# A change to a kernel

A Trainium2 kernel in raw Bass. Each change is traced through the code before it is run; then its result is given, and at the end why.

## The inputs

The reference program's inputs, by name, type and shape:

~~~text
x: float32 [32, 128, 256]
ctx_1024: float32 [32, 128, 256]
g_xattn: float32 [1]
g_ffn: float32 [1]
L0_xattn_wq_w: float32 [256, 256]
L0_xattn_wq_b: float32 [256]
L0_xattn_wk_w: float32 [256, 256]
L0_xattn_wk_b: float32 [256]
L0_xattn_wv_w: float32 [256, 256]
L0_xattn_wv_b: float32 [256]
L0_xattn_dense_w: float32 [256, 256]
L0_xattn_dense_b: float32 [256]
L0_ffn_router_w: float32 [256, 14]
L0_ffn_w1: float32 [14, 256, 512]
L0_ffn_b1: float32 [14, 512]
L0_ffn_w2: float32 [14, 512, 256]
L0_ffn_b2: float32 [14, 256]
~~~

## The kernel

This version passes the check below. Parts that the changes do not touch are left out, as marked.

~~~python
from contextlib import ExitStack
import numpy as np
import concourse.bass as bass
from concourse import mybir
P = 128
B = 32
D = 256
DC = D // P
H = 16
DH = D // H
HQ = 4
QUADS = H // HQ
# ... lines 13 to 16 left out
E = 14
F = 512
FC = F // P
TOK = B * P
# ... lines 21 to 25 left out
R = 5
# ... lines 27 to 30 left out
ROW = D + 2
MEAN = D
RSTD = D + 1
NEG = -1.0e9
EPS = 1e-5
NO_TOKEN = TOK
NAMES = E * REGION + IDLE_ROWS
RANK = D
# ... lines 39 to 45 stand in the diff
B2_AT = B1_AT + FC
UPW = B2_AT + D
F32 = mybir.dt.float32
BF16 = mybir.dt.bfloat16
# ... lines 50 to 56 left out
def build_constants():
    p = np.arange(P)[:, None]
    j = np.arange(P)[None, :]
    e = np.arange(E)[None, :]
    blocks = {
        "ident": (p == j),
        "headmask": (p // DH) % HT == np.arange(HT)[None, :],
        "later": np.where((np.arange(RT)[None, :] > p % RT) | (p % RT == RT - 1), NEG, 0.0),
        "rows_of": np.concatenate(
            [np.where(p % RT < RT - 1, j == RT * g + p % RT, j < RT * g) for g in range(P // RT)], axis=1),
        "before": (p < j),
        "first": np.broadcast_to(16.0 - e, (P, E)),
        "next_region": np.broadcast_to(REGION * (e + 1), (P, E)),
        "region": np.broadcast_to(REGION * e, (P, E)),
        "token": P * np.arange(B)[None, :] + p,
    }
    at = 0
    for name, block in blocks.items():
        CONST_COLS[name] = (at, at + block.shape[1])
        at += block.shape[1]
    return np.concatenate([np.asarray(b, dtype=np.float32) for b in blocks.values()], axis=1)
class Batch:
    def __init__(self, i, k):
        self.i, self.k = i, k
        self.n = i * 4 + k
        self.slot = k % 4
        self.par = k % 2
        self.round = i + k // 4
        self.static = isinstance(i, int)
    def ok(self, last=B - 1):
        return not self.static or 0 <= self.n <= last
    def back(self, k):
        return Batch(self.i, self.k - k)
def wait(eng, sem, value):
    if isinstance(value, int) and value <= 0:
        return
    eng.wait_ge(sem, value)
def run_steps(eng, step):
    for t in range(12):
        step(Batch(0, t))
    with eng.Fori(3, B // 4 - 1) as i:
        for j in range(4):
            step(Batch(i, j))
    for t in range(B - 4, B + 2):
        step(Batch(t // 4, t % 4))
def transfers(s, mixed):
# ... lines 103 to 109 stand in the diff
    out_rows = out.rearrange("b s d -> (b s) d")
    with ExitStack() as ctx:
        def sb(name, shape, dt=F32):
            return ctx.enter_context(nc.sbuf_tensor(name, shape, dt))
        def sem(name):
            return ctx.enter_context(nc.semaphore(name))
        w_ring = sb("w_ring", [P, R, UPW])
        W2 = sb("W2", [P, E, FC, D])
        C = sb("C", [P, consts.shape[1]])
# ... lines 119 to 121 left out
        ident = const("ident")
# ... lines 123 to 126 left out
        rows = sb("rows", [P, 4, ROW])
# ... lines 128 to 142 left out
        rank_at = sb("rank_at", [P, 2, E])
        pos_f = sb("pos_f", [P, 2])
        pos = sb("pos", [P, 4], I32)
# ... lines 146 to 156 stand in the diff
        stats2 = sb("stats2", [P, 4, 6])
        guarded2 = sb("guarded2", [P, 4, 1])
        negmax = sb("negmax", [P, 2, H])
# ... lines 160 to 164 left out
        def part(n):
            taken[0] += n
            assert taken[0] <= ARENA, taken
            return arena[:, taken[0] - n:taken[0]]
        wq_sb = part(DC * D).rearrange("p (c n) -> p c n", c=DC)
        wk_sb = part(DC * D).rearrange("p (c n) -> p c n", c=DC)
        wv_sb = part(DC * D).rearrange("p (c n) -> p c n", c=DC)
        xn = part(2 * D).rearrange("p (r d) -> p r d", r=2)
        x_in = part(4 * D).rearrange("p (r d) -> p r d", r=4)
# ... lines 174 to 180 stand in the diff
        resid_bias = part(D)
        x_biased = part(4 * D).rearrange("p (r d) -> p r d", r=4)
        xh_t = part(4 * D).rearrange("p (r c s) -> p r c s", r=4, c=DC)
        q_t = part(2 * D).rearrange("p (r c s) -> p r c s", r=2, c=DC)
        k_t = part(D).rearrange("p (c s) -> p c s", c=DC)
        values = part(4 * H * VB).rearrange("p (r e h w) -> p r e h w", r=4, e=HT, h=HG)
        probs = part(QUADS * HQ * P).rearrange("p (q v k) -> p q v k", q=QUADS, v=HQ)
        probs_t = part(QUADS * HQ * P).rearrange("p (q v s) -> p q v s", q=QUADS, v=HQ)
        rinv_rep = part(D)
        rinv_t = part(D)
# ... lines 191 to 196 stand in the diff
        g_xt = sb("g_xt", [P, 3, DC, P])
        hid_t = sb("hid_t", [P, 3, FC, P])
        g_xn = sb("g_xn", [P, 3, D])
# ... lines 200 to 231 left out
        bank = [ctx.enter_context(nc.psum_tensor(f"bank{k}", [P, 512], F32)) for k in range(8)]
# ... lines 233 to 243 left out
        out_w_loaded = sem("out_w_loaded")
# ... lines 245 to 253 left out
        out_bias_done = sem("out_bias_done")
        router_loaded = sem("router_loaded")
        router_folded = sem("router_folded")
# ... lines 257 to 265 stand in the diff
        logits_ready = sem("logits_ready")
        resid_bias_ready = sem("resid_bias_ready")
        stats_done = sem("stats_done")
# ... lines 269 to 279 left out
        rstd_ready = sem("rstd_ready")
# ... lines 281 to 343 left out
        def _(sp):
            def hold(sem_, value):
                wait(sp, sem_, value)
                if not isinstance(value, int):
                    sp.sem_inc(load_waits, 1)
            def load_x(b):
                hold(x_used, b.n - 3)
                hold(xn_ready, b.n - 3)
                sp.dma_start(x_in[:, b.slot, :], x_view[:, bass.ds(b.n, 1), :]
                             .rearrange("s b d -> s (b d)")).then_inc(x_loaded[b.slot], 16)
            def load_c(b):
                hold(v_done, b.n - 3)
# ... lines 356 to 361 stand in the diff
            def load_names(r, s):
                row = sp.value_load(slot_rows[0:1, bass.ds(s, 1)], min_val=0, max_val=NAMES - P)
                sp.dma_start(slot_names[:, bass.ds(s, 1), :].rearrange("p s o -> p (s o)"), token_names[bass.ds(row, P), :]
                             ).then_inc(names_loaded[r], 16)
            def load_half_names(r, s):
                j = s - FULL
                for at, where in ((0, half_rows), (HALF, fixed_rows)):
                    row = sp.value_load(where[0:1, j:j + 1], min_val=0, max_val=NAMES - HALF)
                    sp.dma_start(slot_names[at:at + HALF, s, :], token_names[bass.ds(row, HALF), :]
                                 ).then_inc(names_loaded[r], 16)
            def load_resident(e, behind=0):
                hold(base_ready, behind)
                sp.dma_start(W1[:, e, :], w1b[e, :, 0:DC * F]).then_inc(resident_loaded[e], 16)
            def load_up(r, s):
                ex = sp.value_load(slot_expert[0:1, bass.ds(s, 1)], min_val=0, max_val=E - 1)
                sp.dma_start(w_ring[:, r, :], w1b[bass.ds(ex, 1), :, :].rearrange("e p n -> (e p) n")
                             ).then_inc(up_loaded[r], 16)
            def step(t):
# ... lines 380 to 385 stand in the diff
                if t.static and 5 <= t.n < 12:
                    for e in (2 * (t.n - 5), 2 * (t.n - 5) + 1):
                        sp.dma_start(W2[:, e, :, :].rearrange("p c n -> p (c n)"), w2[e]).then_inc(experts_loaded, 16)
            load_x(Batch(0, 0))
            sp.dma_start(C[:, 0:FIRST_CONSTS], consts[:, 0:FIRST_CONSTS]).then_inc(ident_loaded, 16)
            sp.dma_start(wq_sb, wq).then_inc(q_w_loaded, 16)
            load_x(Batch(0, 1))
            sp.dma_start(C[:, FIRST_CONSTS:], consts[:, FIRST_CONSTS:]).then_inc(consts_loaded, 16)
# ... lines 394 to 401 stand in the diff
                hold(base_ready, s - R + 1)
                load_up(s % R, s)
            for r in range(4):
# ... lines 405 to 409 left out
            store(batch(27))
# ... lines 411 to 416 left out
            store(batch(28))
# ... lines 418 to 421 left out
            hold(scores_ready, B)
            hold(x_used, B)
            load_resident(0)
            load_resident(1)
            store(batch(29))
# ... lines 427 to 434 left out
            sp.dma_start(b1_sb[:, :], b1).then_inc(b1_loaded, 16)
# ... lines 436 to 454 left out
            for k in range(SLOTS - R, SLOTS):
                sp.wait_ge(out_stored[k % R], 16 * (k // R + 1))
        @block.gpsimd
        def _(pool):
# ... lines 459 to 475 left out
            def hold(sem_, value):
                wait(pool, sem_, value)
                if not isinstance(value, int):
                    pool.sem_inc(pool_waits, 1)
            def guarded(var, safe, counter):
                pool.tensor_scalar(safe, var, EPS, None, ALU.add).then_inc(counter, 1)
            def inverse_std(b, safe, at, counter, done_):
                hold(counter, b.n + 1)
                pool.tensor_tensor(at, safe, half[:, :], ALU.pow).then_inc(done_, 1)
# ... lines 485 to 503 left out
            def fetch(r, s, source=token_rows):
                hold(names_loaded[r], 16 * transfers(s, 2))
                pool.tensor_copy(fetch_idx[:, r:r + 1], slot_names[:, bass.ds(s, 1), 0]).then_inc(fetch_named, 1)
                hold(fetch_named, s + 1)
                pool.indirect_dma_start(
                    out=g_rows[:, r, :], out_offset=None, in_=source,
                    in_offset=bass.IndirectOffsetOnAxis(ap=fetch_idx[:, r:r + 1], axis=0)
                ).then_inc(rows_fetched[r], 16)
            def store(r, s):
                hold(idx_ready, s + 1)
                hold(out_ready, s + 1)
                pool.indirect_dma_start(
                    out=out_rows, out_offset=bass.IndirectOffsetOnAxis(ap=g_name[:, r, 0:1], axis=0),
# ... lines 517 to 522 left out
            def replicate(c):
                hold(rinv_ready, c.n + 1)
                for gr in range(DC):
                    ins = pool.tensor_copy(
                        rinv_rep[:, gr * P:(gr + 1) * P].rearrange("p (j e w) -> p j e w", j=HQ, e=HT),
                        rinv[:, gr * HG:(gr + 1) * HG].rearrange("p (e j o) -> p j e o", j=HQ, o=1)
                        .to_broadcast([P, HQ, HT, DH]))
                ins.then_inc(rinv_rep_ready, 1)
# ... lines 531 to 551 stand in the diff
                hold(logits_centred, h.n + 1)
                pool.tensor_scalar(logits[:, h.slot, :], centred[:, :], rows[:, h.slot, RSTD:ROW], None,
                                   ALU.mult).then_inc(logits_ready, 1)
            def name_pair(g):
                for b in (g.back(1), g):
                    hold(name_stored[b.slot], b.round * 16 + 16)
                    pool.tensor_copy(name[:, b.slot, 0:1],
                                     const("token")[:, bass.ds(b.n, 1)]).then_inc(token_written, 1)
                hold(token_written, g.n + 1)
                hold(pos_ready, g.n + 1)
                hold(weight_ready, g.n + 1)
            def step(t):
                a1, a2, c, h, g = t.back(1), t.back(2), t.back(4), t.back(5), t.back(7)
# ... lines 565 to 573 stand in the diff
                    hold(moments_ready, a1.n + 1)
                    guarded(moments[:, a1.slot, 1:2], rstd[:, a1.slot, 0:1], rstd_step)
                if h.ok():
                    centre(h)
                if a1.ok():
                    inverse_std(a1, rstd[:, a1.slot, 0:1], rstd[:, a1.slot, 1:2], rstd_step, rstd_ready)
                if h.ok():
                    inverse_rows(h)
                if t.static and t.n == 1:
                    blank_out()
                first = a2.static and a2.n == 0
# ... lines 585 to 590 left out
                if t.static and t.n == 33:
# ... lines 592 to 595 left out
                if a2.ok():
                    hold(x_loaded[a2.slot], (a2.round + 1) * 16)
                    hold(x2_ready, a2.n - 3)
                    pool.tensor_tensor(x_biased[:, a2.slot, :], x_in[:, a2.slot, :], resid_bias,
                                       ALU.add).then_inc(x_used, 1)
                if h.ok():
                    finish_logits(h)
                if g.ok() and g.par == 1:
                    name_pair(g)
                    scatter_name(g.back(1))
                    if t.static and t.n == 30:
                        scatter_name(g)
                if g.back(1).ok() and g.par == 0 and not (t.static and t.n == 31):
                    scatter_name(g.back(1))
                if t.static and t.n == 4:
                    pool.wait_ge(consts_loaded, 16)
                    write_blanks()
                if t.static and t.n == 7:
# ... lines 614 to 617 left out
            def names(g):
                name_pair(g)
                scatter_name(g.back(1))
                scatter_name(g)
            def refetch(s):
                hold(base_ready, s - R + 1)
                fetch(s % R, s, early_rows)
# ... lines 625 to 638 stand in the diff
            refetch(5)
            names(batch(29))
            refetch(6)
            refetch(7)
            names(batch(31))
# ... lines 644 to 648 left out
            for r in range(4):
                hold(row_stored[r], 16 * (B // 4))
# ... lines 651 to 657 left out
        def _(act):
            act.dma_start(gate_raw[:, :], gates.to_broadcast([P, 2])).then_inc(gates_loaded, 16)
            act.dma_start(c_in[:, 0, :, :].rearrange("p c s -> p (c s)"), ctxt[:, 0, :]).then_inc(c_loaded[0], 16)
            act.dma_start(wk_sb, wk).then_inc(k_w_loaded, 16)
            act.dma_start(bqk_sb, bqk).then_inc(bqk_loaded, 16)
            act.dma_start(bv_sb, bv).then_inc(small_loaded, 16)
            act.dma_start(bd_rep, bd.to_broadcast([P, D])).then_inc(small_loaded, 16)
            act.dma_start(bd_cols, bd_column).then_inc(small_loaded, 16)
            act.wait_ge(gates_loaded, 16)
            act.activation(gate[:, :], gate_raw[:, :], ACT.Tanh).then_inc(tanh_done, 1)
            def hold(sem_, value):
                wait(act, sem_, value)
                if not isinstance(value, int):
                    act.sem_inc(scalar_waits, 1)
# ... lines 672 to 675 left out
            def load_half(r, s):
# ... lines 677 to 679 left out
                act.dma_start(w_ring[:, r, 0:B2_AT], weights[:, 0:B2_AT]).then_inc(up_loaded[r], 16)
                act.dma_start(w_ring[0:HALF, r, B2_AT:UPW], weights[0:HALF, B2_AT:UPW]).then_inc(up_loaded[r], 16)
                act.dma_start(w_ring[HALF:P, r, B2_AT:UPW], w1b[j, HALF:P, B2_AT:UPW]).then_inc(up_loaded[r], 16)
# ... lines 683 to 716 left out
            def exponentials(b, q):
                act.wait_ge(max_ready, b.n * 4 + (q + 1))
                wait(act, probs_transposed, b.n * 4 + (q - 3))
# ... lines 720 to 724 left out
            def transposed_probs(n, q):
                act.wait_ge(probs_transposed, n.n * 4 + (q + 1))
                wait(act, av_done, n.n)
                act.activation(probs_t[:, q, :, :].rearrange("p v s -> p (v s)"),
                               bank[4 + q % 2][:, :], ACT.Copy).then_inc(probs_t_scalar, 1)
            def transposed_rows(a):
                act.wait_ge(xh_transposed, a.n + 1)
                wait(act, q_done, a.n - 3)
                wait(act, dense_done, a.n - 3)
                act.activation(xh_t[:, a.back(2).slot, :, :].rearrange("p c s -> p (c s)"),
                               bank[6][:, 0:D], ACT.Copy).then_inc(xh_ready, 1)
            def biased_keys(a):
# ... lines 737 to 739 left out
                wait(act, k_masked_ready, a.n)
# ... lines 741 to 744 left out
            def spread_values(b):
                act.wait_ge(v_done, b.n + 1)
                wait(act, av_done, b.n - 3)
# ... lines 748 to 790 left out
        def _(dve):
# ... lines 792 to 796 left out
                dve.tensor_copy(before_bf[:, :], const("before")).then_inc(consts_cast, 1)
# ... lines 798 to 803 left out
            def fold_gate():
                dve.wait_ge(out_bias_done, 1)
                dve.tensor_tensor(resid_bias, bank[5][:, 0:D], bd_rep, ALU.add).then_inc(bv_spread, 1)
                dve.wait_ge(bv_spread, 2)
                dve.tensor_scalar(resid_bias, resid_bias, gate[:, 0:1], None, ALU.mult).then_inc(resid_bias_ready, 1)
                dve.tensor_scalar(wd_sb[:, :, 0:D], wd_sb[:, :, 0:D], gate[:, 0:1], None, ALU.mult).then_inc(wd_scaled, 1)
            def widen_router():
# ... lines 811 to 813 left out
                dve.tensor_copy(rw_sum[:, :], bank[7][:, 32:32 + E]).then_inc(router_wide, 1)
            def keep_router_bias():
                dve.wait_ge(router_bias_done, 1)
                dve.tensor_copy(rw_bias[:, :], bank[7][:, 48:48 + E]).then_inc(router_ready, 1)
# ... lines 818 to 898 left out
            def up(r, s, at=bank[3]):
                dve.wait_ge(gx_transposed, s + 1)
                dve.tensor_copy(g_xt[:, RING[r], :, :].rearrange("p c s -> p (c s)"), at[:, 0:D]).then_inc(gx_ready, 1)
            def norm(r, s):
                dve.wait_ge(rows_fetched[r], s // R * 16 + 16)
                wait(dve, gx_transposed, s - 1)
                dve.tensor_scalar(g_xn[:, RING[r], :], g_rows[:, r, 0:D], g_rows[:, r, MEAN:RSTD], g_rows[:, r, RSTD:ROW],
                                  ALU.subtract, ALU.mult).then_inc(gx_normed, 1)
            def start_out(r, s):
                wait(dve, out_stored[r], s // R * 16)
# ... lines 909 to 912 left out
                dve.scalar_tensor_tensor(g_out[:, r, :], w_ring[:, r, B2_AT:B2_AT + D], g_name[:, r, 1:2].bitcast(F32),
                                         g_rows[:, r, 0:D], ALU.mult, ALU.add).then_inc(base_ready, 1)
            def result(r, s):
                dve.wait_ge(base_ready, s + 1)
                dve.wait_ge(y_done, s + 1)
                dve.scalar_tensor_tensor(g_out[:, r, :], y_bank[r][:, 0:D], g_name[:, r, 1:2].bitcast(F32),
                                         g_out[:, r, :], ALU.mult, ALU.add).then_inc(out_ready, 1)
            def hidden(s):
                j = s - FULL
                dve.wait_ge(half_hid_done, j + 1)
                wait(dve, hid_turned, j - 1)
# ... lines 924 to 947 left out
            def transposed_probs(b, q):
                dve.wait_ge(probs_transposed, b.n * 4 + (q + 1))
                wait(dve, av_done, b.n)
                dve.tensor_copy(probs_t[:, q, :, :].rearrange("p v s -> p (v s)"),
                                bank[4 + q % 2][:, :]).then_inc(probs_t_vector, 1)
            def normed(n):
                dve.wait_ge(rstd_ready, n.n + 1)
                dve.tensor_scalar(xn[:, n.par, :], x_in[:, n.slot, :], moments[:, n.slot, 0:1], rstd[:, n.slot, 1:2],
                                  ALU.subtract, ALU.mult).then_inc(xn_ready, 1)
            def reciprocals():
                dve.tensor_copy(rinv_t, bank[5][:, 0:D]).then_inc(rinv_t_ready, 1)
            def normalise(c):
                dve.wait_ge(rinv_t_ready, c.n + 1)
                dve.wait_ge(av_done, c.n + 1)
                wait(dve, dense_done, c.n)
# ... lines 963 to 978 stand in the diff
                dve.scalar_tensor_tensor(centred[:, :], rw_sum[:, :], rows[:, h.slot, MEAN:RSTD],
                                         summed[:, h.slot, :], ALU.mult, ALU.subtract).then_inc(logits_centred, 1)
                dve.wait_ge(rstd2_ready, h.n + 1)
                dve.wait_ge(logits_centred, h.n + 1)
                dve.tensor_scalar(logits[:, h.slot, :], centred[:, :], rows[:, h.slot, RSTD:ROW], -1.0,
                                  ALU.mult, ALU.mult).then_inc(logits_ready, 1)
            def reciprocal(b):
                dve.wait_ge(probs_ready, b.n * H + H)
                wait(dve, rinv_rep_ready, b.n)
                dve.reciprocal(rinv[:, :], rsum[:, b.par, :]).then_inc(rinv_ready, 1)
            def rank_copy(f):
                dve.wait_ge(onehot_ready, f.n + 1)
                return dve.tensor_tensor(rank_at[:, :, :],
                                        bank[5][:, RANK:RANK + 2 * E].rearrange("p (r e) -> p r e", r=2),
                                        const("region").rearrange("p (o e) -> p o e", o=1)
                                        .to_broadcast([P, 2, E]), ALU.add)
            def close_route(f, mixed):
                base = (f.n - 1) * 4
                dve.wait_ge(exp_logits_ready, f.n + 1)
                dve.tensor_reduce(exp_sum[:, :], exp_logits[:, :, :], axis=AX_X,
                                  op=ALU.add).then_inc(route_step, 1)
                dve.tensor_tensor(pair_seen[:, :], onehot[:, 0, :], onehot[:, 1, :],
                                  ALU.add).then_inc(route_step, 1)
                dve.wait_ge(mixed_ready, mixed)
                dve.tensor_tensor(rank_at[:, :, :], rank_at[:, :, :], onehot[:, :, :],
                                  ALU.mult).then_inc(route_step, 1)
# ... lines 1005 to 1007 left out
                if not (f.static and f.n == B - 1):
                    dve.tensor_tensor(seen[:, :], seen[:, :], pair_seen[:, :], ALU.add).then_inc(seen_ready, 2)
                dve.wait_ge(route_step, base + 7)
                dve.tensor_reduce(pos_f[:, :], rank_at[:, :, :], axis=AX_X,
                                  op=ALU.add).then_inc(pos_summed, 2)
                dve.wait_ge(route_step, base + 8)
                for n in (f.back(1), f):
                    wait(dve, name_stored[n.slot], n.round * 16 + 16)
                dve.tensor_scalar(name[:, f.slot - 1:f.slot + 1, 1].bitcast(F32),
                                  exp_inv[:, :], gate[:, 1:2], None, ALU.mult).then_inc(weight_ready, 2)
                dve.wait_ge(pos_summed, f.n + 1)
                dve.tensor_copy(pos[:, f.slot - 1:f.slot + 1], pos_f[:, :]).then_inc(pos_ready, 2)
            def choose(e):
# ... lines 1021 to 1029 left out
                dve.tensor_tensor(route_order[:, :, :], route_eq[:, :, :],
                                  const("first").rearrange("p (o e) -> p o e", o=1).to_broadcast([P, 2, E]),
                                  ALU.mult).then_inc(route_step, 1)
# ... lines 1033 to 1039 left out
            def row_stats(c):
                dve.wait_ge(x2_ready, c.n + 1)
                dve.bn_stats(stats2[:, c.slot, :], rows[:, c.slot, 0:D]).then_inc(stats2_done, 1)
            def row_moments(c):
                dve.wait_ge(stats2_done, c.n + 1)
                dve.sem_inc(vector_waits, 1)
                dve.bn_aggr(rows[:, c.slot, MEAN:ROW], stats2[:, c.slot, :]).then_inc(moments2_ready, 1)
            def step(t):
# ... lines 1048 to 1059 left out
                if a1.ok():
                    wait(dve, xh_transposed, a1.n - 1)
# ... lines 1062 to 1077 left out
                if t.static and t.n == 30:
# ... lines 1079 to 1081 left out
                if b.static and b.n == 0:
                    keep_router_bias()
                if t.static and t.n == 30:
                    early_tiles(3)
                if a2.ok():
                    if a2.static and a2.n == 0:
                        dve.wait_ge(bqk_loaded, 16)
                    dve.wait_ge(q_done, a2.n + 1)
                    wait(dve, scores_ready, a2.n - 1)
                    for ch in range(DC):
                        ins = dve.tensor_scalar(q_t[:, a2.par, ch, :], bank[6][:, ch * P:(ch + 1) * P],
                                                bqk_sb[:, ch:ch + 1], float(DH) ** -0.5, ALU.add, ALU.mult)
                    ins.then_inc(q_ready, 1)
                    if a2.static and a2.n == 0:
                        cast_constants()
# ... lines 1097 to 1102 stand in the diff
                    early_tiles(4)
                if c.ok():
                    row_stats(c)
                if t.static and t.n == 31:
                    early_tiles(5)
                if a.ok():
                    dve.wait_ge(x_loaded[a.slot], (a.round + 1) * 16)
# ... lines 1110 to 1112 left out
                if t.static and t.n == 31:
# ... lines 1114 to 1118 left out
                if t.static and t.n == 31:
                    early_tiles(7)
                if c.ok():
# ... lines 1122 to 1128 stand in the diff
            dve.memset(t_at, 0.0)
            dve.memset(t_taken, 0.0)
            run_steps(dve, step)
            last = batch(B - 1)
# ... lines 1133 to 1138 left out
            normalise(batch(30))
# ... lines 1140 to 1144 left out
            residual(batch(30), bank[7])
# ... lines 1146 to 1148 left out
            finish_logits(batch(29))
            row_stats(batch(30))
            choose(batch(29))
            row_moments(batch(30))
# ... lines 1153 to 1156 left out
            rank_copy(batch(29)).then_inc(mixed_ready, 1)
# ... lines 1158 to 1210 left out
        def _(pe):
# ... lines 1212 to 1230 left out
            def up(r, s):
                pe.wait_ge(up_loaded[r], 16 * transfers(s, 3))
                pe.wait_ge(gx_ready, s + 1)
                for f in range(FC):
                    for ch in range(DC):
                        at = ch * F + f * P
# ... lines 1237 to 1239 left out
            def down(r, s, ex):
                pe.wait_ge(hid_t_ready, s + 1)
                wait(pe, out_ready, s - 1)
# ... lines 1243 to 1247 left out
            def half_up(s):
                j = s - FULL
                pe.wait_ge(gx_ready, s + 1)
                wait(pe, hidden_ready, j)
# ... lines 1252 to 1323 left out
            def fold_router():
                pe.wait_ge(router_loaded, 16)
                pe.wait_ge(v_raw_ready, 1)
                for half_ in range(DC):
                    for ch in range(DC):
                        pe.matmul(bank[7][:, half_ * E:(half_ + 1) * E], wd_turned_sb[:, ch, half_ * P:(half_ + 1) * P],
                                  rw_sb[:, ch, :], start=(ch == 0), stop=(ch == DC - 1))
                for ch in range(DC):
                    ins = pe.matmul(bank[7][:, 32:32 + E], ones, rw_sb[:, ch, :], start=(ch == 0), stop=(ch == DC - 1))
                ins.then_inc(router_folded, 1)
            def router_bias():
                pe.wait_ge(router_wide, 1)
                for ch in range(DC):
                    pe.matmul(bank[7][:, 48:48 + E], bv_rep[:, ch, :], wd_sb[:, ch, D:WIDE], start=(ch == 0), stop=False)
                for ch in range(DC):
                    ins = pe.matmul(bank[7][:, 48:48 + E], bd_spread[:, ch, :], rw_sb[:, ch, :],
                                    start=False, stop=(ch == DC - 1))
                ins.then_inc(router_bias_done, 1)
            def ranks():
                at = bank[5][:, RANK:RANK + 2 * E]
                pe.matmul(at, before_bf[:, :], onehot[:, :, :].rearrange("p r e -> p (r e)"),
                          start=True, stop=False)
                pe.matmul(at[:, E:2 * E], ones_bf[:, :], onehot[:, 0, :], start=False, stop=False)
                for r in range(2):
                    ins = pe.matmul(at[:, r * E:(r + 1) * E], ones_bf[:, :], seen[:, :],
                                    start=False, stop=(r == 1))
                return ins
            def transpose_reciprocals():
                for ch in range(DC):
# ... lines 1353 to 1366 stand in the diff
                    for half_ in range(DC):
                        for ch in range(DC):
                            ins = pe.matmul(bank[6][:, at + half_ * P:at + (half_ + 1) * P],
# ... lines 1370 to 1372 left out
                if b.static and b.n == 0:
                    pe.wait_ge(out_w_loaded, 16 * 2)
# ... lines 1375 to 1378 left out
                    pe.wait_ge(consts_cast, 1)
                if b.ok():
                    pe.wait_ge(q_ready, b.n + 1)
# ... lines 1382 to 1387 stand in the diff
                    pe.wait_ge(probs_t_vector, c.n * 2 + 2)
                    pe.wait_ge(v_raw_ready, c.n + 2)
                    attend(c)
                if f.ok() and f.par == 1:
                    pe.wait_ge(onehot_ready, f.n + 1)
                    wait(pe, seen_ready, f.n - 1)
                    ranks()
                if t.static and t.n == 30:
                    pe.wait_ge(seen_ready, EARLY_BATCHES)
                    counts(bank[5][:, COUNT:COUNT + E], pair=False)
                if t.static and t.n == 32:
# ... lines 1399 to 1402 left out
                if a.ok():
                    if a.static and a.n == 0:
# ... lines 1405 to 1408 left out
                    projected(0, wq_sb, xh_t[:, t.slot, :, :]).then_inc(q_done, 1)
                if b.static and b.n == 0:
                    fold_router()
                if b.ok():
# ... lines 1413 to 1418 stand in the diff
                    dense(c)
                if b.ok():
                    if b.static and b.n == 0:
                        pe.wait_ge(bv_spread, 2)
                    wait(pe, mixed_ready, t.n - 3)
                    transpose_probs(b, 1)
                if a.ok():
                    if a.static and a.n == 0:
                        pe.wait_ge(v_w_loaded, 16)
                    if a.static and a.n == 1:
                        pe.wait_ge(router_ready, 1)
# ... lines 1430 to 1436 left out
                if a1.ok():
                    if a1.static and a1.n == 0:
# ... lines 1439 to 1441 left out
                    pe.wait_ge(c_loaded[a1.slot], (a1.round + 1) * 16)
                    projected(D, wk_sb, c_in[:, a1.slot, :, :]).then_inc(k_done, 1)
                    if a1.static and a1.n == 0:
# ... lines 1445 to 1461 left out
            pe.wait_ge(q_ready, B)
            pe.wait_ge(k_masked_ready, B)
            pe.wait_ge(x2_ready, 30)
            pe.wait_ge(logits_summed, 30)
# ... lines 1466 to 1470 left out
            pe.wait_ge(v_raw_ready, B)
# ... lines 1472 to 1490 left out
            pe.wait_ge(rinv_rep_ready, B)
            transpose_reciprocals().then_inc(mixed_done, 1)
            pe.wait_ge(x2_ready, 31)
            pe.wait_ge(logits_summed, 31)
# ... lines 1495 to 1497 left out
            pe.wait_ge(attn_ready, B)
# ... lines 1499 to 1505 left out
            pe.wait_ge(onehot_ready, B)
# ... lines 1507 to 1530 left out
def kernel(x, ctx_1024, g_xattn, g_ffn, L0_xattn_wq_w, L0_xattn_wq_b, L0_xattn_wk_w, L0_xattn_wk_b,
           L0_xattn_wv_w, L0_xattn_wv_b, L0_xattn_dense_w, L0_xattn_dense_b, L0_ffn_router_w,
# ... lines 1533 to 1535 left out
    def in_chunks(w):
        return np.asarray(w).reshape(-1, P, w.shape[-1]).transpose(1, 0, 2)
    def column(v):
        return np.asarray(v).reshape(-1, P).T
    def dims(slots):
        return np.concatenate([np.arange(HEAD_OF[q * HQ + j] * DH, (HEAD_OF[q * HQ + j] + 1) * DH) for q, j in slots])
    v_dims = dims([(HT * g + e, j) for e in range(HT) for g in range(DC) for j in range(HQ)])
# ... lines 1543 to 1548 stand in the diff
        "wk": in_chunks(np.asarray(L0_xattn_wk_w).T),
        "wv": in_chunks(np.asarray(L0_xattn_wv_w).T[:, v_dims]),
        "wd": in_chunks(np.asarray(L0_xattn_dense_w).T[out_dims, :]),
        "wd_turned": in_chunks(np.asarray(L0_xattn_dense_w)[:, out_dims]),
        "bqk": np.concatenate([column(L0_xattn_wq_b), column(L0_xattn_wk_b)], axis=1),
# ... lines 1554 to 1560 stand in the diff
            np.broadcast_to(np.asarray(L0_ffn_b2).reshape(E, 1, D), (E, P, D))], axis=2),
        "b1": np.asarray(L0_ffn_b1).reshape(E, FC, P).transpose(2, 0, 1).reshape(P, E * FC),
        "w2": np.asarray(L0_ffn_w2).reshape(E, FC, P, D).transpose(0, 2, 1, 3).reshape(E, P, FC * D),
        "consts": build_constants(),
    }
    arrays = {name: np.ascontiguousarray(a) for name, a in arrays.items()}
# ... lines 1567 to 1569 left out
    out = nc.dram_tensor("out", (B, P, D), F32, kind="ExternalOutput").ap()
    flamingo_kernel(nc, *aps, out)
    r = run_bass_kernel_spmd(nc, [arrays], core_ids=[0])
    return r.results[0]["out"]
~~~

## The check

Each version is built for the chip and then run in the instruction-level simulator with its race detector on. The run must end, and the outputs must be finite and agree with the reference within bounds. A version can fail by a data race, a semaphore race, a deadlock, NaN or inf, wrong values, a read of memory that it has not written, or a refusal by the build. The simulator fills memory that was never written with NaN and refuses most reads of bytes that still belong to an earlier tile.

## Change 1, to the kernel above

~~~diff
--- before.py
+++ after.py
@@ -39,7 +39,9 @@
 COUNT = RANK + 32
 LINES = COUNT + 16
 WIDE = D + E
-XLOGIT = D + 16
+XLOGIT = D + 32
+GROUP = 4
+SPAN = P // GROUP
 ROUND = 1.5 * 2.0 ** 23
 HEAD_OF = [ch * HG + HT * q + v for q in range(QUADS) for ch in range(DC) for v in range(HT)]
 B1_AT = DC * F
@@ -103,7 +105,7 @@
     return sum(1 if u < FULL else mixed for u in range(s % R, s + 1, R))
 def batch(n):
     return Batch(0, n)
-def flamingo_kernel(nc, x, ctxt, gates, wq, wk, wv, wd, wd_turned, bqk, bv, bd, bd_column, rw, w1b, b1, w2, consts, out):
+def flamingo_kernel(nc, x, xt, ctxt, gates, wq, wk, wv, wd, wd_turned, bqk, bv, bd, bd_column, rw, w1b, b1, w2, consts, out):
     token_rows = nc.dram_tensor("token_rows", [TOK + P, ROW], F32, kind="Internal").ap()
     token_names = nc.dram_tensor("token_names", [NAMES, 2], I32, kind="Internal").ap()
     x_view = x.rearrange("b s d -> s b d")
@@ -146,11 +148,11 @@
         name = sb("name", [P, 4, 2], I32)
         stats = sb("stats", [P, 4, 6])
         moments = sb("moments", [P, 4, 2])
-        rstd = sb("rstd", [P, 4, 3])
-        given = sb("given", [P, 4, E])
+        rstd = sb("rstd", [P, 4, 2])
+        x_logits = sb("x_logits", [P, GROUP, E])
+        x_logits_t = sb("x_logits_t", [P, P])
         summed = sb("summed", [P, 4, E])
-        scaled = sb("scaled", [P, E])
-        from_mean = sb("from_mean", [P, 2, E])
+        from_mean = sb("from_mean", [P, E])
         centred = sb("centred", [P, E])
         rw_sum = sb("rw_sum", [P, E])
         rw_bias = sb("rw_bias", [P, E])
@@ -174,7 +176,8 @@
         c_in = part(4 * D).rearrange("p (r c s) -> p r c s", r=4, c=DC)
         k_masked = part(2 * DC * HT * P).rearrange("p (r c v s) -> p r c v s", r=2, c=DC, v=HT)
         wd_sb = part(DC * WIDE).rearrange("p (c n) -> p c n", c=DC)
-        rw_sb = part(DC * E).rearrange("p (c n) -> p c n", c=DC)
+        rw_wide = part(DC * SPAN).rearrange("p (c n) -> p c n", c=DC)
+        rw_sb = rw_wide[:, :, 0:E]
         bqk_sb = part(2 * DC)
         bv_sb = part(DC)
         bd_cols = part(DC)
@@ -191,6 +194,7 @@
         attn_t = part(D)
         W1 = arena[:, 0:E * DC * F].rearrange("p (e n) -> p e n", e=E)
         u_sb = arena[:, E * DC * F:E * DC * F + 2 * F].rearrange("p (r n) -> p r n", r=2)
+        x_t = w_ring[:, R - 1, 0:GROUP * D].rearrange("p (k c s) -> p k c s", k=GROUP, c=DC)
         bd_rep = attn_t
         bv_rep = x_biased[:, 3, :].rearrange("p (c s) -> p c s", c=DC)
         g_rows = sb("g_rows", [P, R, ROW])
@@ -257,9 +261,11 @@
         router_wide = sem("router_wide")
         router_bias_done = sem("router_bias_done")
         router_ready = sem("router_ready")
-        logits_scaled = sem("logits_scaled")
-        given_step = sem("given_step")
-        given_ready = sem("given_ready")
+        xt_loaded = sem("xt_loaded")
+        x_logits_done = sem("x_logits_done")
+        x_logits_kept = sem("x_logits_kept")
+        x_logits_turned = sem("x_logits_turned")
+        x_logits_ready = sem("x_logits_ready")
         centre_ready = sem("centre_ready")
         logits_summed = sem("logits_summed")
         logits_centred = sem("logits_centred")
@@ -356,6 +362,11 @@
                 sp.dma_start(c_in[:, b.slot, :, :].rearrange("p c s -> p (c s)"),
                              ctxt[:, bass.ds(b.n, 1), :].rearrange("p b n -> p (b n)")
                              ).then_inc(c_loaded[b.slot], 16)
+            def load_xt(t):
+                hold(x_logits_done, t.round)
+                sp.dma_start(x_t.rearrange("p k c s -> p (k c s)"),
+                             xt[:, bass.ds(t.round * GROUP, GROUP), :].rearrange("p b n -> p (b n)")
+                             ).then_inc(xt_loaded, 16)
             def store(b):
                 hold(rstd2_ready, b.n + 1)
                 sp.dma_start(token_rows[bass.ds(b.n * P, P), :], rows[:, b.slot, :]).then_inc(row_stored[b.slot], 16)
@@ -380,6 +391,8 @@
                 if t.ok() and not (t.static and t.n < 2):
                     load_x(t)
                     load_c(t)
+                    if t.k % GROUP == 1:
+                        load_xt(t)
                 b = t.back(7)
                 if b.ok():
                     store(b)
@@ -394,8 +407,9 @@
             sp.dma_start(wv_sb, wv).then_inc(v_w_loaded, 16)
             load_c(Batch(0, 1))
             sp.dma_start(wd_sb[:, :, 0:D], wd).then_inc(out_w_loaded, 16)
-            sp.dma_start(rw_sb, rw).then_inc(out_w_loaded, 16)
+            sp.dma_start(rw_wide, rw).then_inc(out_w_loaded, 16)
             sp.dma_start(wd_turned_sb, wd_turned).then_inc(router_loaded, 16)
+            load_xt(Batch(0, 0))
             run_steps(sp, step)
             def next_up(s):
                 hold(hid_t_ready, s - R + 1)
@@ -531,21 +545,13 @@
             def row_scale(h):
                 guarded_rows(h)
                 inverse_rows(h)
-            def given_logits(c):
-                hold(logits_summed, c.n - 3)
-                pool.tensor_tensor(rstd[:, c.slot, 2:3], rstd[:, c.slot, 0:1], rstd[:, c.slot, 1:2], ALU.mult)
-                hold(given_ready, c.n)
-                pool.tensor_scalar(from_mean[:, 0, :], rw_sum[:, :], moments[:, c.slot, 0:1], None,
-                                   ALU.mult).then_inc(given_step, 1)
-                hold(given_step, c.n + 1)
-                pool.tensor_tensor(given[:, c.slot, :], from_mean[:, 0, :], rw_bias[:, :], ALU.add).then_inc(given_ready, 1)
             def centre(h):
-                pool.tensor_scalar(from_mean[:, 1, :], rw_sum[:, :], rows[:, h.slot, MEAN:RSTD], None,
+                pool.tensor_scalar(from_mean[:, :], rw_sum[:, :], rows[:, h.slot, MEAN:RSTD], None,
                                    ALU.mult).then_inc(centre_ready, 1)
             def finish_logits(h):
                 hold(logits_summed, h.n + 1)
                 hold(centre_ready, h.n + 1)
-                pool.tensor_tensor(centred[:, :], summed[:, h.slot, :], from_mean[:, 1, :],
+                pool.tensor_tensor(centred[:, :], summed[:, h.slot, :], from_mean[:, :],
                                    ALU.subtract).then_inc(logits_centred, 1)
                 hold(rstd2_ready, h.n + 1)
                 hold(onehot_ready, h.n - 3)
@@ -565,9 +571,6 @@
                 if c.ok():
                     hold(mixed_done, t.n - 4)
                     replicate(c)
-                    if c.static and c.n == 0:
-                        pool.wait_ge(router_ready, 1)
-                    given_logits(c)
                 if h.ok():
                     guarded_rows(h)
                 if a1.ok():
@@ -625,14 +628,12 @@
             pool.wait_ge(mixed_done, 30)
             replicate(batch(30))
             row_scale(batch(29))
-            given_logits(batch(30))
             fetch(2, 2, early_rows)
             names(batch(27))
             pool.wait_ge(mixed_done, 31)
             replicate(batch(31))
             fetch(3, 3, early_rows)
             row_scale(batch(30))
-            given_logits(batch(31))
             fetch(4, 4, early_rows)
             row_scale(batch(31))
             store(0, 0)
@@ -963,16 +964,26 @@
                 dve.tensor_tensor(attn_t, bank[7][:, 0:D], rinv_t, ALU.mult).then_inc(attn_ready, 1)
             def residual(c, at=bank[0]):
                 dve.wait_ge(dense_done, c.n + 1)
-                dve.wait_ge(given_ready, c.n + 1)
-                dve.scalar_tensor_tensor(scaled[:, :], at[:, XLOGIT:XLOGIT + E], rstd[:, c.slot, 2:3],
-                                         given[:, c.slot, :], ALU.mult, ALU.add).then_inc(logits_scaled, 1)
                 dve.wait_ge(x_used, c.n + 1)
                 wait(dve, row_stored[c.slot], c.round * 16)
                 dve.tensor_tensor(rows[:, c.slot, 0:D], at[:, 0:D], x_biased[:, c.slot, :],
                                   ALU.add).then_inc(x2_ready, 1)
                 wait(dve, logits_ready, c.n - 3)
-                dve.wait_ge(logits_scaled, c.n + 1)
-                dve.tensor_tensor(summed[:, c.slot, :], at[:, D:WIDE], scaled[:, :], ALU.add).then_inc(logits_summed, 1)
+                dve.wait_ge(x_logits_ready, c.round + 1)
+                dve.tensor_tensor(summed[:, c.slot, :], at[:, D:WIDE], x_logits[:, c.slot, :],
+                                  ALU.add).then_inc(logits_summed, 1)
+            def keep_x_logits(t):
+                dve.wait_ge(x_logits_done, t.round + 1)
+                dve.tensor_copy(x_logits_t[:, :], bank[0][:, XLOGIT:XLOGIT + P]).then_inc(x_logits_kept, 1)
+            def biased_x_logits(t):
+                if t.static and t.n == 3:
+                    dve.wait_ge(router_ready, 1)
+                dve.wait_ge(x_logits_turned, t.round + 1)
+                wait(dve, logits_summed, t.n - 3)
+                dve.tensor_tensor(x_logits[:, :, :],
+                                  bank[0][:, XLOGIT:XLOGIT + P].rearrange("p (k e) -> p k e", k=GROUP)[:, :, 0:E],
+                                  rw_bias[:, :].rearrange("p (o e) -> p o e", o=1).to_broadcast([P, GROUP, E]),
+                                  ALU.add).then_inc(x_logits_ready, 1)
             def finish_logits(h):
                 dve.wait_ge(logits_ready, h.n)
                 dve.wait_ge(logits_summed, h.n + 1)
@@ -1097,6 +1108,10 @@
                         fold_gate()
                 if c.ok():
                     residual(c)
+                if t.ok() and t.k % GROUP == 2:
+                    keep_x_logits(t)
+                if t.ok() and t.k % GROUP == 3:
+                    biased_x_logits(t)
                 if b.ok():
                     transposed_probs(b, 1)
                 if t.static and t.n == 31:
@@ -1122,7 +1137,7 @@
                     row_moments(c)
                 if a.ok():
                     dve.wait_ge(stats_done, a.n + 1)
-                    wait(dve, given_ready, a.n - 3)
+                    wait(dve, rstd_ready, a.n - 3)
                     dve.sem_inc(vector_waits, 1)
                     dve.bn_aggr(moments[:, a.slot, :], stats[:, a.slot, :]).then_inc(moments_ready, 1)
             dve.memset(t_one, 1.0)
@@ -1353,14 +1368,20 @@
                     ins = pe.transpose(bank[5][:, ch * P:(ch + 1) * P], rinv_rep[:, ch * P:(ch + 1) * P], ident)
                 return ins
             def dense(c, at=bank[0]):
-                for ch in range(DC):
-                    pe.matmul(at[:, XLOGIT:XLOGIT + E], xh_t[:, c.back(2).slot, ch, :], rw_sb[:, ch, :],
-                              start=(ch == 0), stop=(ch == DC - 1))
                 pe.wait_ge(attn_ready, c.n + 1)
                 for ch in range(DC):
                     ins = pe.matmul(at[:, 0:WIDE], attn_t[:, ch * P:(ch + 1) * P], wd_sb[:, ch, :],
                                     start=(ch == 0), stop=(ch == DC - 1))
                 ins.then_inc(dense_done, 1)
+            def multiply_x_logits(t):
+                pe.wait_ge(xt_loaded, (t.round + 1) * 16)
+                for ch in range(DC):
+                    for k in range(GROUP):
+                        ins = pe.matmul(bank[0][SPAN * k:SPAN * (k + 1), XLOGIT:XLOGIT + P], rw_wide[:, ch, :],
+                                        x_t[:, k, ch, :], start=(ch == 0), stop=(ch == DC - 1))
+                ins.then_inc(x_logits_done, 1)
+            def turn_x_logits():
+                pe.transpose(bank[0][:, XLOGIT:XLOGIT + P], x_logits_t[:, :], ident).then_inc(x_logits_turned, 1)
             def step(t):
                 a1, a, b, c, f = (t.back(k) for k in (1, 2, 3, 4, 6))
                 def projected(at, w, src):
@@ -1382,6 +1403,10 @@
                     pe.wait_ge(k_masked_ready, b.n + 1)
                     wait(pe, x2_ready, b.n - 1)
                     wait(pe, logits_summed, b.n - 1)
+                    if t.k % GROUP == 3:
+                        pe.wait_ge(x_logits_kept, t.round + 1)
+                    if t.k % GROUP == 0:
+                        wait(pe, x_logits_ready, t.round)
                     scores(b)
                 if c.ok():
                     pe.wait_ge(probs_t_scalar, c.n * 2 + 2)
@@ -1413,6 +1438,12 @@
                     transpose_probs(b, 0)
                 if b.static and b.n == 0:
                     router_bias()
+                if t.ok() and t.k % GROUP == 2:
+                    if t.static and t.n == 2:
+                        pe.wait_ge(out_w_loaded, 16 * 2)
+                    multiply_x_logits(t)
+                if t.ok() and t.k % GROUP == 3:
+                    turn_x_logits()
                 if c.ok():
                     if c.static and c.n == 0:
                         pe.wait_ge(wd_scaled, 1)
@@ -1543,6 +1574,7 @@
     out_dims = dims([(HT * g + e, j) for g in range(DC) for j in range(HQ) for e in range(HT)])
     arrays = {
         "x": x,
+        "xt": np.asarray(x).reshape(B, P, DC, P).transpose(3, 0, 2, 1).reshape(P, B, DC * P),
         "ctxt": np.asarray(ctx_1024).reshape(B, P, DC, P).transpose(3, 0, 2, 1).reshape(P, B, DC * P),
         "gates": np.concatenate([np.asarray(g_xattn), np.asarray(g_ffn)]).reshape(1, 2),
         "wq": in_chunks(np.asarray(L0_xattn_wq_w).T),
@@ -1554,7 +1586,7 @@
         "bv": column(np.asarray(L0_xattn_wv_b)[out_dims]),
         "bd": np.asarray(L0_xattn_dense_b).reshape(1, D),
         "bd_column": column(L0_xattn_dense_b),
-        "rw": in_chunks(L0_ffn_router_w),
+        "rw": np.pad(in_chunks(L0_ffn_router_w), ((0, 0), (0, 0), (0, SPAN - E))),
         "w1b": np.concatenate([
             np.asarray(L0_ffn_w1).reshape(E, DC, P, F).transpose(0, 2, 1, 3).reshape(E, P, DC * F),
             np.asarray(L0_ffn_b1).reshape(E, FC, P).transpose(0, 2, 1),
~~~

### Trace

1. Inventory, in the diff's order.
 - Constants: XLOGIT becomes 288, GROUP = 4, SPAN = 32.
 - Signature and arrays: new input `xt` after `x`; `rw` padded to 32 columns.
 - SBUF: `given`, `scaled`, the third `rstd` column and one `from_mean` row go. `x_logits` [128,4,14] and `x_logits_t` [128,128] come. `rw_wide` replaces `rw_sb` in the arena, and `x_t` aliases w_ring slot 4.
 - Semaphores: three removed, five added.
 - SP: `load_xt`, called once before the loop and then in steps with k % 4 == 1.
 - Pool: `given_logits` removed, with its wait on router_ready.
 - DVE: `residual` reads x_logits; `keep_x_logits`, `biased_x_logits` added; bn_aggr now waits on rstd_ready.
 - PE: `dense` loses its XLOGIT matmuls; `multiply_x_logits`, `turn_x_logits` and two waits before `scores(b)` added.

2. Shapes. `bank[0][:, 288:416]` fits 512 columns and is disjoint from dense's 0:270. `x_t` takes 4*256 = 1024 floats of UPW = 1024+4+256 = 1284. HEAD_OF gives HT = 2. The arena grows by 2*32-2*14 = 36 floats against an assert on ARENA; ARENA and VB are left out, so no sum can be formed. Elsewhere SBUF grows about 384 bytes.

3. Arithmetic. `xt` is [dim in chunk, batch, chunk*token], so `x_t[:, k, ch, :]` is x of batch 4r+k, transposed. With `rw_wide[:, ch, :]` stationary, output partition 32k+e, column s holds x@rw. The transpose gives row s, column 32k+e, and the `[:, :, 0:E]` view picks the experts. The old term was xhat@rw*std + mean*sum(rw) + bias, which equals x@rw + bias. Values agree. The pad columns are zeros, so no unwritten bytes enter x_logits_t.

4. Do the interleaved accumulations spoil one another? The loop runs ch=0 for k=0..3, then ch=1. Each output is 32 partitions at 0/32/64/96. The Trainium skill's PSUM page says a starting matmul clears bits over the bank times the quadrants it writes, and that groups in different quadrants are independent. Each group's start hits only its own quadrant. The TensorE page also allows column tiles at these partitions. The later dense with start clears bits but not data, after both ch are complete.

5. SP trips. The pre-loop load is round 0. At t=5, round 1, `hold(x_logits_done, 1)`; t=9, round 2; in the loop j=1, n=13..25, round i=3..6; t=29, round 7. That is eight loads. At t=33 `t.ok()` is false. PE waits `(t.round + 1) * 16` at t=2,6,...,30: 16 to 128. Only one load is outstanding, since each next one waits for the multiply that consumed its predecessor, so xt_loaded cannot be met by mixed increments. x_t's write-after-read is covered by the same hold.

6. Bank 0, first trips. PE t=2: b=-1, so no scores precede; multiply follows `out_w_loaded` 32. DVE keeps after x_logits_done 1. PE t=3: `scores(0)` waits x_logits_kept 1. Then transpose_probs(0,0), router_bias, then turn writes bank 0. Could ACT or DVE still read scores there? The old dense wrote bank 0 at this same point behind the same transpose_probs call, whose own lines are left out. Its printed counterpart, `max_ready` in exponentials, orders the max before the exp. At t=4 `wait(pe, x_logits_ready, t.round)` is 1, met by biased at t=3.

7. Bank 0, middle trips. At t=6 PE issues multiply, then dense(2); DVE does residual(2) after dense_done 3, then keep. At t=7 PE issues turn, then dense(3); DVE residual(3) waits dense_done 4, then biased reads. So the new DVE reads follow every PE write of that step. PE's next write is scores at t+1, behind x2_ready, logits_summed and the new wait. No collision. At t=32, round 8: x_logits_ready reaches 8 at t=31.

8. x_logits reuse. biased(7) overwrites all four entries after `logits_summed >= 4`, and residual(3) came just before on DVE. residual(4) at t=8 wants x_logits_ready 2. In the loop c = Batch(i, j-4), round i-1, so the value is i; biased ran in step 4i-1. Batches 28..31 want 8, ready at t=31. x_logits_t: keep(6) waits multiply(6), which PE completes after turn(3); matmuls complete in program order per the TensorE page.

9. Cycle at start? DVE's `fold_gate`, before keep(2), waits out_bias_done. PE's scores(0) at t=3 now waits keep. The out-bias matmul must then precede scores(0) on PE. The block `if b.static and b.n == 0` with `out_w_loaded` stands before scores; its inner four lines are left out, so its increment is unseen, but its position and the out_w wait fit. DVE's wait for router_ready at t=3 comes after `keep_router_bias` in the same step, and PE's router_bias precedes turn.

10. Removed pool waits. router_ready had also ordered pool's reads of rw_sum and its write of x_biased slot 3, which `bv_rep` shares and PE router_bias reads at t=3. Is that write at pool t=5 now loose? Before it in that step stands `hold(mixed_done, t.n - 4)`, value 1. Batch 0's mixed_done needs pool's replicate(0) at t=4, and PE's reciprocal transpose for it comes at c=0, after router_bias. PE router_bias itself waited router_wide, so rw_sum is ordered too before centre(0) at t=5.

11. given_ready waits. Moments slot a-4 is read by pool's guarded; `rstd_ready >= a.n - 3` follows inverse_std, which follows rstd_step. DVE's normed read precedes, and `wait(dve, xh_transposed, a1.n - 1)` earlier in the step covers it. Row statistics: row_moments(c) overwrites MEAN and RSTD that centre(c-4) and finish_logits(c-4) read; residual's `wait(dve, logits_ready, c.n - 3)` still covers it. xh_t's remaining reader is the q projection, with the act waits unchanged.

12. w_ring slot 4 at the end. SP's step issues no load_up, and load_up takes an expert number from slot_expert; early_tiles(4) to (7) run at DVE t=31, after keep(30) waited x_logits_done 8. The exact write of slot_expert and wd_turned_sb's home are left out; nothing printed puts either in conflict.

13. Operand rules: biased takes one PSUM input and an SBUF broadcast; Pool gains no PSUM access.

14. Weighing: no fault follows from printed lines. The riskiest access is turn_x_logits and its read sharing bank 0 with scores and dense; `wait(pe, x_logits_ready, t.round)` and residual's dense_done wait close it. Residual doubt lies in ARENA and the hidden out-bias lines. A pass is expected.

Verdict before the run: it passes the check (chance of passing: 82 in 100).

### Result

The version passed the check. It also gave the right result on a Trainium2 chip.

## Why change 1 passed

A near version failed with a data race:

~~~text
RaceCondition: Single-core race (core 0)
READ(rw_bias) without proper synchronization with prior op WRITE(rw_bias) which is DVE instruction #31, but this READ is only synchronized with DVE instructions through #28.
Prior Instruction I-4393 : DVE TensorCopy wait:S[router_bias_done]>=1 out=[dt.float32@rw_bias_set:[[14, 128], [1, 14]]] in=[dt.float32@bank7_set+48:[[512, 128], [1, 14]]]  update:S[router_ready]++1
Current Instruction I-4398 : DVE TensorTensor wait:S[x_logits_turned]>=1 out=[dt.float32@x_logits_set:[[56, 128], [1, 56]]] in=[dt.float32@bank0_set+288:[[512, 128], [32, 4], [1, 14]], dt.float32@rw_bias_set:[[14, 128], [0, 4], [1, 14]]] op=AluOpType.add  update:S[x_logits_ready]++1
~~~

From that version to this one:

~~~diff
--- before.py
+++ after.py
@@ -977,4 +977,6 @@
                 dve.tensor_copy(x_logits_t[:, :], bank[0][:, XLOGIT:XLOGIT + P]).then_inc(x_logits_kept, 1)
             def biased_x_logits(t):
+                if t.static and t.n == 3:
+                    dve.wait_ge(router_ready, 1)
                 dve.wait_ge(x_logits_turned, t.round + 1)
                 wait(dve, logits_summed, t.n - 3)
~~~

The place most easily broken is `rw_bias`. Before the change Pool read it in `given_logits`, behind `pool.wait_ge(router_ready, 1)`. The change removes both, and DVE now reads `rw_bias` in `biased_x_logits`, in step 3, the step in which `keep_router_bias` is expected to write it (DVE's batch offsets are left out).

Writer and reader then share one engine. The rule comes from the Trainium skill's VectorE page: the pipeline flush after each op does not make a same-engine read-after-write safe. The line that keeps it right is `dve.wait_ge(router_ready, 1)` under `t.n == 3`. `rw_bias` is written once, so one wait serves all later trips.

The near version lacks only that wait. Its message names the pair: I-4393 writes `rw_bias` and increments `router_ready`; I-4398 reads it after waiting only for `x_logits_turned`, and is synchronized with DVE through #28 while the write is #31. `turn_x_logits` follows `router_bias` on PE, which starts the copy but does not show that it finished.

The page also says one intervening DVE op removed the stale read it measured, so harm on a chip is unclear for the near version (not run there). The passing version gave the right result on the chip.

The trace in hindsight. The forecast was right, but the decisive dependency was not argued. Step 9 meets the wait only as a possible cycle: "DVE's wait for router_ready at t=3 comes after `keep_router_bias`". It never says that the wait is what makes `rw_bias` complete before the read. Step 10 lists what the removed Pool wait ordered and omits the `rw_bias` read itself. Step 14 puts the top risk in bank 0, which no near version tested.

Steps 6, 9, 10 and 12 rest partly on left-out lines; step 2 leaves ARENA open. The pass settles the ARENA assert and the out-bias order for this build.

To carry over. When a read of a once-written buffer moves from another engine onto the writer's own VectorE queue, and the old reader's wait is removed, check that a wait or an explicit drain makes the write complete before the new read.
